# A change to a kernel

A Trainium2 kernel in raw Bass. Each change is traced through the code before it is run; then its result is given, and at the end why.

## The inputs

From the reference program:

~~~python
kernel_name = 'mk_conv_attn_hybrid_d2_conv_nchw512_r2_014330'
~~~

The reference program's inputs, by name, type and shape:

~~~text
x: float32 [8, 256, 32, 32]
L0_conv_gamma: float32 [1, 256, 1, 1]
L0_conv_w_qkv: float32 [768, 256]
L0_conv_w_out: float32 [256, 256]
L0_conv_cpb_w0: float32 [64, 2]
L0_conv_cpb_b0: float32 [64]
L0_conv_cpb_w1: float32 [64, 64]
L0_conv_cpb_b1: float32 [64]
L0_conv_cpb_w2: float32 [8, 64]
L0_conv_cpb_b2: float32 [8]
L1_attn_W: float32 [256, 768]
L1_attn_b: float32 [768]
L1_ffn_gate_weight: float32 [1, 256, 8]
L1_ffn_experts: float32 [8, 256, 256]
~~~

## The kernel

This version passes the check below. Parts that the changes do not touch are left out, as marked.

~~~python
import concourse.bass as bass
from concourse import mybir
from collections import namedtuple
from contextlib import ExitStack
W1S = 16.0
SLOW = 2.0 ** -6
def build(nc, x, gamma, wqkv, wout, w1q, b1cols, b1v, gatew, experts, relt, cw0, cb0, cw1, cb1, cw2, cb2,
          ident, rot, etab, out):
    F32, F16, U32 = mybir.dt.float32, mybir.dt.float16, mybir.dt.uint32
    ALU = mybir.AluOpType
    ACT = mybir.ActivationFunctionType
    AX = mybir.AxisListType
# ... lines 13 to 18 left out
    HG = H // G
# ... lines 20 to 35 left out
    KTU = NT
# ... lines 37 to 47 left out
    with ctx:
# ... lines 49 to 84 left out
        def token_phase(kind, rooms, early, tables):
            with ExitStack() as es:
# ... lines 87 to 178 left out
                with nc.Block() as block:
# ... lines 180 to 245 left out
                    def _(pe):
# ... lines 247 to 262 left out
                        for name in order:
# ... lines 264 to 274 left out
                            elif what == "tp":
# ... lines 276 to 284 left out
                            elif what == "bc":
# ... lines 286 to 289 left out
                            elif what == "qk":
# ... lines 291 to 308 left out
                    def _(act):
# ... lines 310 to 323 left out
                        for name in order:
# ... lines 325 to 330 left out
                            if what == "qk":
# ... lines 332 to 338 left out
                                elif w != 1:
# ... lines 340 to 344 left out
                            elif what == "v" and kind == 0:
# ... lines 346 to 350 left out
                            elif what == "v" and m == 0:
# ... lines 352 to 355 left out
                    def _(pool):
# ... lines 357 to 374 left out
                        for name in order:
# ... lines 376 to 384 left out
                            elif kind == 1 and what == "v" and m == 0:
                                turned_low(u, 1)
                    @block.vector
                    def _(dve):
# ... lines 389 to 395 left out
                        for name in order:
# ... lines 397 to 411 left out
                            elif what == "tp":
# ... lines 413 to 420 left out
                            elif what == "bc":
# ... lines 422 to 429 left out
                            elif what == "qk":
# ... lines 431 to 455 left out
                            elif kind == 1:
# ... lines 457 to 464 left out
        def attention_first():
            with ExitStack() as es:
# ... lines 467 to 482 left out
                sums = zf[:, o2:o2 + 2 * HG * CH].rearrange("p (r j n) -> p r j n", r=2, j=HG)
                acc = zf[:, o2 + 2 * HG * CH:o2 + 3 * HG * CH].rearrange("p (j n) -> p j n", j=HG)
# ... lines 485 to 500 left out
                MOVED = 1
                ADDS = KTU - 2 - MOVED
                STEPS = KTU - 1
                FIN, BACK = 2, 2
                def prob(n):
                    u, kt = divmod(n, KTU)
                    return sums[:, u % 2] if kt == 0 else ring[:, (u * STEPS + kt - 1) % PR]
                PIECES = 4
                sems = [ssem(n) for n in ("stk0", "stk1", "v_in0", "v_in1", "out_st", "m_in0", "m_in1", "fill",
                                          "max_full", "max_read", "full", "exps", "weighed", "acc_ok", "moved", "recd", "taken",
                                          "scaled", "hi", "fin")]
                (stk0, stk1, v_in0, v_in1, out_st, m_in0, m_in1, fill, max_full, max_read,
# ... lines 513 to 539 left out
                def max_products(pe, n, u, ms, max_ps=max_ps):
                    g, first = queries(u)
                    if ms[0] == MH:
                        pe.wait_ge(max_read, n)
                        nc.tensor.transpose(max_ps[n % len(max_ps)][0:HG * TT, 0:P], row_min[:], idf[:]).then_inc(max_full, 1)
# ... lines 545 to 547 left out
                    for c in range(NC):
                        for i, m in enumerate(ms):
# ... lines 550 to 554 left out
                            if c == NC - 1:
                                last.then_inc(max_full, 1)
                def max_reduce(dve, n, u, m, max_ps=max_ps):
                    g, first = queries(u)
                    dve.wait_ge(max_full, n + 1)
# ... lines 560 to 567 left out
                AHEAD_ = KTU + 2
# ... lines 569 to 571 left out
                first_jobs = [(0, 2 * i, 2 * i + 1) for i in range(MH // 2)] + [(0, MH)] + [
                    (1, *ms) for i in range(AHEAD_ - KTU) for ms in (EARLY[i], LATE[i]) if ms]
                early_jobs, late_jobs, job_at, jobs_done = [], [], {}, 0
                for n in range(NU * KTU + DEN + 1):
                    u, i = divmod(n + AHEAD_, KTU)
# ... lines 577 to 580 left out
                    if n % KTU == DEN and n >= KTU:
                        late_jobs[n].append((n // KTU - 1, "den"))
                    for job in early_jobs[n] + late_jobs[n]:
                        for m in job[1:]:
                            job_at[(job[0], m)] = jobs_done
# ... lines 586 to 612 left out
                with nc.Fori(0, B // NB) as i_:
                    with nc.Block() as block:
                        @block.sync
                        def _(sp):
# ... lines 617 to 622 left out
                            for u in range(NU):
# ... lines 624 to 631 left out
                                if u + 1 < NU:
                                    move_maxima(sp, u + 1, job_at[(u + 1, MH)] + 1)
# ... lines 634 to 643 left out
                        def _(pe):
# ... lines 645 to 665 left out
                            def do(jobs):
                                for job in jobs:
                                    u = job[0]
                                    if job[1] == "den":
                                        denominators(job_at[job], u)
# ... lines 671 to 674 left out
                                    max_products(pe, job_at[(u, job[1])], u, job[1:])
                            def weigh(n):
# ... lines 677 to 683 left out
                                for j in range(HG):
                                    last = nc.tensor.matmul(out_ps[j * D:(j + 1) * D, :],
                                                            V[:, q % 2, kt, j * D:(j + 1) * D],
                                                            prob(n)[:, j, :], start=(kt == 0), stop=(kt == KTU - 1),
                                                            skip_group_check=True)
                                last.then_inc(weighed, 1)
                            def denominators(n, u):
                                pe.wait_ge(max_read, n - 1)
                                if u < NU - 1:
                                    pe.wait_ge(acc_ok, ADDS * (u + 1))
                                    parts = [prob(KTU * u + KTU - 1), sums[:, u % 2]]
                                else:
                                    pe.wait_ge(moved, 16 * MOVED * (u + 1))
                                    pe.wait_ge(acc_ok, ADDS * (u + 1) - 2)
                                    parts = [sums[:, u % 2], prob(KTU * u + KTU - 1), prob(KTU * u + KTU - 2), acc]
                                for i, part in enumerate(parts):
                                    for j in range(HG):
                                        last = nc.tensor.matmul(max_ps[n % 2][j * D:(j + 1) * D, 0:CH], den_w[:], part[:, j, :],
                                                                start=(i == 0), stop=(i == len(parts) - 1),
                                                                skip_group_check=True)
                                last.then_inc(max_full, 1)
# ... lines 705 to 714 left out
                        def _(act):
# ... lines 716 to 720 left out
                            for s in range(NS_ + SU):
# ... lines 722 to 728 left out
                                if kt == 0 and j == 0 and u >= 2:
                                    act.wait_ge(max_full, job_at[(u - 2, "den")] + 1)
                                if kt >= 1 and j == 0 and u * STEPS + kt - 1 >= PR:
                                    u, kt = divmod(u * STEPS + kt - 1 - PR, STEPS)
                                    act.wait_ge(weighed, KTU * u + kt + 2)
                                    if kt < MOVED:
                                        act.wait_ge(moved, 16 * (MOVED * u + kt + 1))
                                    elif kt < STEPS - 1:
                                        act.wait_ge(acc_ok, ADDS * u + max(kt - MOVED, 1))
                                    else:
                                        act.wait_ge(max_full, job_at[(u, "den")] + 1)
                                act.wait_ge(full, s + 1)
                                nc.scalar.activation(prob(n)[:, head, :], score_ps[s % 3], ACT.Exp).then_inc(exps, 1)
                        @block.gpsimd
                        def _(pool):
# ... lines 744 to 754 left out
                            def move_tile(n):
                                u, kt = divmod(n, KTU)
                                pool.wait_ge(exps, HG * (n + 1))
                                if kt == 1:
                                    pool.wait_ge(weighed, KTU * u + 1)
                                if MOVED * u + kt >= 2:
                                    pool.wait_ge(moved, 16 * (MOVED * u + kt - 1))
                                nc.gpsimd.dma_start(sums[:, u % 2].rearrange("p j n -> p (j n)"), prob(n).rearrange("p j n -> p (j n)"),
                                                    accum_op=ALU.add).then_inc(moved, 16)
                            def add_tile(n):
                                u, kt = divmod(n, KTU)
                                first = kt == MOVED + 2
                                done = ADDS * u + kt - MOVED - 2
                                pool.wait_ge(exps, HG * (n + 1))
                                if done >= 1:
                                    pool.wait_ge(acc_ok, done)
                                nc.gpsimd.tensor_tensor(acc, prob(n - 1) if first else acc, prob(n), ALU.add).then_inc(acc_ok, 1)
                            def add_sums(u):
                                pool.wait_ge(moved, 16 * MOVED * (u + 1))
                                pool.wait_ge(acc_ok, ADDS * (u + 1) - 1)
                                nc.gpsimd.tensor_tensor(sums[:, u % 2], sums[:, u % 2], acc, ALU.add).then_inc(acc_ok, 1)
                            for n in range(NU * KTU):
                                u, kt = divmod(n, KTU)
                                if kt == 0 and u >= 1:
                                    add_sums(u - 1)
                                if kt == 1:
                                    move_tile(n)
                                if kt == FIN and u >= BACK:
                                    finish(u - BACK)
                                if MOVED + 2 <= kt < KTU - (1 if u < NU - 1 else 2):
                                    add_tile(n)
                            for u in range(NU - BACK, NU):
                                finish(u)
                        @block.vector
                        def _(dve):
                            def take_sums(n, u):
                                dve.wait_ge(max_full, n + 1)
                                if u >= 2:
                                    dve.wait_ge(scaled, u - 1)
                                nc.vector.tensor_copy(rec[:, u % 2, :], max_ps[n % 2][:, 0:CH]).then_inc(max_read, 1)
                            def reciprocal(u, piece):
                                dve.wait_ge(max_read, job_at[(u, "den")] + 1)
                                c = slice(piece * CH // PIECES, (piece + 1) * CH // PIECES)
                                nc.vector.reciprocal(rec[:, u % 2, c], rec[:, u % 2, c]).then_inc(recd, 1)
                            def do(jobs):
                                for job in jobs:
                                    for m in job[1:]:
                                        if m == "den":
                                            take_sums(job_at[job], job[0])
                                        else:
                                            max_reduce(dve, job_at[(job[0], m)], job[0], m)
                            for n in range(NU * KTU + DEN + 1 + PIECES):
                                if n < len(early_jobs):
                                    do(early_jobs[n])
                                u, piece = divmod(n - KTU - DEN - 1, KTU)
                                if u >= 0 and 0 <= piece < PIECES:
                                    reciprocal(u, piece)
                                if n < len(late_jobs):
                                    do(late_jobs[n])
                    reset(sems)
        def attention_keys_first():
            with ExitStack() as es:
                def ssem(name):
                    return es.enter_context(nc.semaphore(f"{name}_kf"))
                def tile(name, shape, dt):
                    return es.enter_context(nc.sbuf_tensor(f"{name}_kf", shape, dt))
                QHH, KHL = range(2)
                QL, KH1 = range(2)
                LAST = 2 * D - 1
                stacks = tile("stacks", [P, 2, 2, HG, N], F16)
                lows = tile("lows", [P, 2, 2, HG // 2, N], F16)
                V = tile("V", [P, 2, NT, C], F32)
                res_ = tile("res", [P, 2, KT, N], F32)
                row_min = tile("row_min", [P, HG * TT], F32)
                max_row = tile("max_row", [HG * TT, 2, P], F16)
                PR = 6
                o1, o2 = HG * CH * PR, HG * CH * (PR + 1)
                ring = zf[:, 0:o1].rearrange("p (r j n) -> p r j n", r=PR, j=HG)
                acc = zf[:, o1:o2].rearrange("p (j n) -> p j n", j=HG)
                sums = tile("sums", [P, 2, HG, CH], F32)
                rec = zf[:, o2:o2 + 2 * CH].rearrange("p (r n) -> p r n", r=2)
                oS = tile("oS", [P, 2, CH], F32)
                oN = tile("oN", [P, CH], F32)
                den_w = tile("den_w", [P, D], F32)
                max_ps = [PS[:, 2 * i:2 * i + 2, :].rearrange("p a n -> p (a n)") for i in range(2)]
                early_ps = [PS[:, 6:8, :].rearrange("p a n -> p (a n)")]
                score_ps = [PS[:, 4 + i, :] for i in range(3)]
                out_ps = PS[:, 7, :]
                UB = G * NC
                NU = NB * UB
                NG = NB * G
                SU = KTU * HG
                NS_ = NU * SU
                MH = HG * TT
# ... lines 849 to 856 stand in the diff
                    return sums[:, u % 2] if kt == 0 else ring[:, (u * STEPS + kt - 1) % PR]
                sems = [ssem(n) for n in ("stk0", "stk1", "v_in0", "v_in1", "x_in0", "x_in1", "out_st0", "out_st1", "m_in0",
                                          "m_in1", "emb_in", "high_in", "fill", "max_full", "max_read", "full", "exps", "weighed",
                                          "acc_ok", "moved", "recd", "taken", "scaled", "fin")]
                (stk0, stk1, v_in0, v_in1, x_in0, x_in1, out_st0, out_st1, m_in0, m_in1, emb_in, high_in, fill, max_full, max_read,
                 full, exps, weighed, acc_ok, moved, recd, taken, scaled, fin) = sems
                stk, v_in, x_in, out_st, m_in = (stk0, stk1), (v_in0, v_in1), (x_in0, x_in1), (out_st0, out_st1), (m_in0, m_in1)
                def load_group(sp, q, b, g):
                    src = batch(qk_dram[1], b)[:, g].rearrange("a s (j d) n -> d (a s) j n", d=D)
                    for r, s in ((0, 0), (1, 2), (2, 0), (3, 2)):
                        sp.dma_start(stacks[r * D:(r + 1) * D, q % 2, QHH], src[:, s]).then_inc(high_in if r == 3 else stk[q % 2], 16)
                    for h in range(2):
                        for first, st, s in ((0, QL, 1), (D, QL, 3), (0, KH1, 4)):
                            first += 2 * D * h
                            sp.dma_start(lows[first:first + D, q % 2, st], src[:, s, h:HG:2]).then_inc(stk[q % 2], 16)
                    for r, c, s in ((0, 0, 4), (2, 0, 5), (0, 1, 5), (2, 1, 4)):
                        keys = slice(c * CH, (c + 1) * CH)
                        sp.dma_start(stacks[r * D:(r + 1) * D, q % 2, KHL, :, keys], src[:, s, :, keys]).then_inc(stk[q % 2], 16)
                def load_rest(sp, q, b, g, loads):
                    src = batch(qk_dram[1], b)[:, g].rearrange("a s (j d) n -> d (a s) j n", d=D)
                    sp.wait_ge(high_in, 16 * loads)
                    sp.dma_start(stacks[4 * D - 1:4 * D, q % 2, QHH], src[D - 1:D, 3]).then_inc(stk[q % 2], 16)
                def load_values(sp, n, b):
                    sp.dma_start(V[:, n % 2], batch(v_dram[1], b).rearrange("a p t c -> (a p) t c")).then_inc(v_in[n % 2], 16)
                def load_residual(sp, n, b):
                    sp.dma_start(res_[:, n % 2], batch(x1_dram, b).rearrange("a p k n -> (a p) k n")).then_inc(x_in[n % 2], 16)
                def queries(u):
                    return (u // NC) % G, (u % NC) * CH
                def move_maxima(sp, u, jobs):
                    slot, first = queries(u)
                    sp.wait_ge(max_read, jobs)
                    for j in range(HG):
                        row = j % 2 * 2 * D + LAST
                        sp.dma_start(lows[row:row + 1, slot, QL, j // 2, first:first + CH].rearrange("p (t n) -> p t n", n=P),
                                     max_row[j * TT:(j + 1) * TT, u % 2, :]).then_inc(m_in[u % 2], 16)
                def max_product(pe, n, u, m, max_ps=max_ps):
                    slot, first = queries(u)
                    if m == MH:
                        pe.wait_ge(max_read, n)
                        nc.tensor.transpose(max_ps[n % len(max_ps)][0:HG * TT, 0:P], row_min[:], idf[:]).then_inc(max_full, 1)
                        return
                    if n >= len(max_ps):
                        pe.wait_ge(max_read, n + 1 - len(max_ps))
                    j, t = divmod(m, TT)
                    for c in range(NC):
                        half = slice(2 * D * c, 2 * D * (c + 1))
                        last = nc.tensor.matmul(max_ps[n % len(max_ps)][:, c * CH:(c + 1) * CH],
                                                stacks[half, slot, QHH, j, first + t * P:first + (t + 1) * P],
                                                stacks[half, slot, KHL, j, c * CH:(c + 1) * CH], start=True, stop=True)
                    last.then_inc(max_full, 1)
                def max_reduce(dve, n, u, m, max_ps=max_ps):
                    dve.wait_ge(max_full, n + 1)
                    if m < MH:
                        nc.vector.tensor_reduce(row_min[:, m:m + 1], max_ps[n % len(max_ps)], AX.X, ALU.min).then_inc(max_read, 1)
# ... lines 911 to 917 stand in the diff
                for n in range(NU * KTU):
                    u, i = divmod(n + AHEAD_, KTU)
                    step_jobs.append(([(u - 1, MH)] if i == 0 and u <= NU else []) +
                                     ([(u, 2 * i), (u, 2 * i + 1)] if u < NU else []))
                job_at, jobs_done = {}, 0
                for n in range(NU * KTU + DEN + 1):
                    if n >= KTU and n % KTU == DEN:
                        job_at[(n // KTU - 1, "den")] = jobs_done
                        jobs_done += 1
                    if n < NU * KTU:
                        for job in step_jobs[n]:
                            job_at[job] = jobs_done
                            jobs_done += 1
                def load_tables(sp):
                    for q in range(2):
                        for into, c, t in ((D, 0, 0), (3 * D, 0, 1), (D, 1, 2), (3 * D, 1, 3)):
                            sp.dma_start(stacks[into:into + D, q, KHL, :, c * CH:(c + 1) * CH],
                                         edram[t, :, c * CH:(c + 1) * CH].unsqueeze(1).broadcast_to([D, HG, CH])
                                         ).then_inc(emb_in, 16)
                        for into in (D, 3 * D):
                            sp.dma_start(lows[into:into + D, q, KH1],
                                         edram[4].unsqueeze(1).broadcast_to([D, HG // 2, N])).then_inc(emb_in, 16)
                def load_tokens(sp):
                    load_group(sp, 0, 0, 0)
                    load_values(sp, 0, 0)
                    load_rest(sp, 0, 0, 0, 1)
                def fill_rows(pool):
                    nc.gpsimd.memset(den_w[:], 1.0).then_inc(fill, 1)
                def first_product(pe, n, job):
                    if n == 0:
                        pe.wait_ge(emb_in, 16 * 12)
                        pe.wait_ge(stk0, LOADS)
                    max_product(pe, n, *job, early_ps)
                def first_reduce(dve, n, job):
                    max_reduce(dve, n, *job, early_ps)
                def first_move(sp):
                    sp.wait_ge(fill, 1)
                    move_maxima(sp, 0, MJ)
                def all_loaded(sp):
                    sp.wait_ge(stk0, LOADS)
                    sp.wait_ge(v_in0, 16)
                    sp.wait_ge(emb_in, 16 * 12)
                    sp.wait_ge(m_in0, 16 * HG)
                    sp.wait_ge(max_read, len(first_jobs))
                yield Early((zf, res_[:].rearrange("p r k n -> p (r k n)")), (), sems, first_jobs, 3, load_tables, load_tokens, fill_rows, first_product, first_reduce,
                            first_move, all_loaded)
                with nc.Fori(0, B // NB) as i_:
                    with nc.Block() as block:
                        @block.sync
                        def _(sp):
                            b0 = i_ * NB
                            load_residual(sp, 0, b0)
                            for u in range(NU):
                                q, bb = u // NC, u // UB
                                if u % NC == 0 and q + 1 < NG:
                                    if q >= 1:
                                        sp.wait_ge(full, u * SU)
                                    load_group(sp, q + 1, (b0 + (q + 1) // G) % B, (q + 1) % G)
                                if u % UB == 0 and bb + 1 < NB:
                                    if bb >= 1:
                                        sp.wait_ge(weighed, u * KTU)
                                    load_values(sp, bb + 1, (b0 + bb + 1) % B)
                                if u % NC == 0 and q + 1 < NG:
                                    load_rest(sp, q + 1, (b0 + (q + 1) // G) % B, (q + 1) % G, q + 1)
                                if u + 1 < NU:
                                    move_maxima(sp, u + 1, job_at[(u + 1, MH)] + 1)
                                if u % UB == 1:
                                    if bb >= 1:
                                        sp.wait_ge(fin, bb * UB)
                                        sp.dma_start(batch(t_dram, b0 + bb - 1).rearrange("a p k n -> (a p) k n"),
                                                     res_[:, (bb - 1) % 2]).then_inc(out_st[(bb - 1) % 2], 16)
                                        sp.wait_ge(out_st[(bb - 1) % 2], 16 * ((bb + 1) // 2))
                                    if bb + 1 < NB:
                                        load_residual(sp, bb + 1, b0 + bb + 1)
                            sp.wait_ge(fin, NU)
                            sp.dma_start(batch(t_dram, b0 + NB - 1).rearrange("a p k n -> (a p) k n"),
                                         res_[:, (NB - 1) % 2]).then_inc(out_st[(NB - 1) % 2], 16)
                            for n in range(2):
                                sp.wait_ge(out_st[n], 16 * (NB // 2))
                                sp.wait_ge(stk[n], LOADS * (NG // 2 - 1 + n))
                                sp.wait_ge(v_in[n], 16 * (NB // 2 - 1 + n))
                                sp.wait_ge(m_in[n], 16 * HG * (NU // 2 - 1 + n))
                        @block.tensor
                        def _(pe):
                            def scores(s):
                                u, (kt, j) = s // SU, divmod(s % SU, HG)
                                slot, first = queries(u)
                                if s % SU == 0 and u >= 1:
                                    pe.wait_ge(m_in[u % 2], 16 * HG * ((u + 1) // 2))
                                for i in range(2):
                                    if s + i >= 3:
                                        pe.wait_ge(exps, s + i - 2)
                                    nc.tensor.matmul(score_ps[(s + i) % 3], stacks[:, slot, KHL, j + i, kt * P:(kt + 1) * P],
                                                     stacks[:, slot, QHH, j + i, first:first + CH], start=True, stop=False,
                                                     skip_group_check=True)
                                for i in range(2):
                                    half = slice(2 * D * i, 2 * D * (i + 1))
                                    nc.tensor.matmul(score_ps[(s + i) % 3], lows[half, slot, KH1, j // 2, kt * P:(kt + 1) * P],
                                                     lows[half, slot, QL, j // 2, first:first + CH], start=False, stop=True,
                                                     skip_group_check=True).then_inc(full, 1)
                            def maxima(n):
                                for u, m in step_jobs[n]:
                                    if m == 0 and u % NC == 0:
                                        q = u // NC
                                        pe.wait_ge(stk[q % 2], LOADS * ((q + 1) // 2))
                                    max_product(pe, job_at[(u, m)], u, m)
                            def weigh(n):
                                u, kt = divmod(n, KTU)
                                g, bb = (u // NC) % G, u // UB
                                if kt == 0 and u % UB == 0 and bb >= 1:
                                    pe.wait_ge(v_in[bb % 2], 16 * ((bb + 1) // 2))
                                if kt == 0 and u >= 1:
                                    pe.wait_ge(taken, u)
                                pe.wait_ge(exps, HG * (n + 1))
                                for j in range(HG):
                                    last = nc.tensor.matmul(out_ps[j * D:(j + 1) * D, :],
                                                            V[:, bb % 2, kt, (g * HG + j) * D:(g * HG + j + 1) * D],
                                                            prob(n)[:, j, :], start=(kt == 0), stop=(kt == KTU - 1),
                                                            skip_group_check=True)
                                last.then_inc(weighed, 1)
                            def denominators(n, u):
# ... lines 1039 to 1049 stand in the diff
                                                                start=(i == 0), stop=(i == len(parts) - 1),
                                                                skip_group_check=True)
                                last.then_inc(max_full, 1)
                            for n in range(NU * KTU + DEN + 1):
                                if n < NU * KTU:
                                    scores(HG * n)
                                if 1 <= n <= NU * KTU:
                                    weigh(n - 1)
                                if n >= KTU and n % KTU == DEN:
                                    denominators(job_at[(n // KTU - 1, "den")], n // KTU - 1)
                                if n < NU * KTU:
                                    scores(HG * n + 2)
                                    maxima(n)
                        @block.scalar
                        def _(act):
                            def take(u):
                                act.wait_ge(weighed, KTU * (u + 1))
                                if u >= 2:
                                    act.wait_ge(scaled, u - 1)
                                nc.scalar.copy(oS[:, u % 2, :], out_ps).then_inc(taken, 1)
                            for s in range(NS_ + SU):
                                n, j = divmod(s, HG)
                                if n >= KTU and n % KTU == TAKE and j == 2:
                                    take(n // KTU - 1)
                                if s >= NS_:
                                    continue
                                u, kt = divmod(n, KTU)
                                if kt == 0 and j == 0 and u >= 2:
                                    act.wait_ge(max_full, job_at[(u - 2, "den")] + 1)
                                if kt >= 1 and j == 0 and u * STEPS + kt - 1 >= PR:
                                    u, kt = divmod(u * STEPS + kt - 1 - PR, STEPS)
# ... lines 1081 to 1090 stand in the diff
                        @block.gpsimd
                        def _(pool):
                            def finish(u):
                                bb, g = u // UB, (u // NC) % G
                                _, first = queries(u)
                                pool.wait_ge(taken, u + 1)
                                pool.wait_ge(recd, PIECES * (u + 1))
                                if u >= 1:
                                    pool.wait_ge(fin, u)
                                nc.gpsimd.tensor_tensor(oN[:], oS[:, u % 2, :], rec[:, u % 2, :], ALU.mult).then_inc(scaled, 1)
                                pool.wait_ge(x_in[bb % 2], 16 * (bb // 2 + 1))
                                pool.wait_ge(scaled, u + 1)
                                r = res_[:, bb % 2, g, first:first + CH]
                                nc.gpsimd.tensor_tensor(r, r, oN[:], ALU.add).then_inc(fin, 1)
                            def move_tile(n):
                                u, kt = divmod(n, KTU)
                                pool.wait_ge(exps, HG * (n + 1))
                                if kt == 1:
                                    pool.wait_ge(weighed, KTU * u + 1)
                                if MOVED * u + kt >= 2:
                                    pool.wait_ge(moved, 16 * (MOVED * u + kt - 1))
                                nc.gpsimd.dma_start(sums[:, u % 2].rearrange("p j n -> p (j n)"), prob(n).rearrange("p j n -> p (j n)"),
                                                    accum_op=ALU.add).then_inc(moved, 16)
                            def add_tile(n):
                                u, kt = divmod(n, KTU)
                                first = kt == MOVED + 2
                                done = ADDS * u + kt - MOVED - 2
                                pool.wait_ge(exps, HG * (n + 1))
                                if done >= 1:
                                    pool.wait_ge(acc_ok, done)
                                nc.gpsimd.tensor_tensor(acc, prob(n - 1) if first else acc, prob(n), ALU.add).then_inc(acc_ok, 1)
                            def add_sums(u):
                                pool.wait_ge(moved, 16 * MOVED * (u + 1))
                                pool.wait_ge(acc_ok, ADDS * (u + 1) - 1)
                                nc.gpsimd.tensor_tensor(sums[:, u % 2], sums[:, u % 2], acc, ALU.add).then_inc(acc_ok, 1)
                            for n in range(NU * KTU):
                                u, kt = divmod(n, KTU)
                                if kt == 0 and u >= 1:
                                    add_sums(u - 1)
                                if kt == 1:
# ... lines 1131 to 1137 stand in the diff
                        @block.vector
                        def _(dve):
                            def reciprocal(u, piece):
                                dve.wait_ge(max_read, job_at[(u, "den")] + 1)
                                c = slice(piece * CH // PIECES, (piece + 1) * CH // PIECES)
                                nc.vector.reciprocal(rec[:, u % 2, c], rec[:, u % 2, c]).then_inc(recd, 1)
                            def take_sums(n, u):
                                dve.wait_ge(max_full, n + 1)
                                if u >= 2:
                                    dve.wait_ge(scaled, u - 1)
                                nc.vector.tensor_copy(rec[:, u % 2, :], max_ps[n % 2][:, 0:CH]).then_inc(max_read, 1)
                            for n in range(NU * KTU + REC + PIECES):
                                u = n // KTU - 1
                                if u >= 0 and n % KTU == DEN:
                                    take_sums(job_at[(u, "den")], u)
                                u, piece = divmod(n - REC, KTU)
                                u -= 1
                                if n < NU * KTU:
                                    for u_, m in step_jobs[n]:
                                        max_reduce(dve, job_at[(u_, m)], u_, m)
                                if u >= 0 and 0 <= piece < PIECES:
                                    reciprocal(u, piece)
                    reset(sems)
        def setup(early):
            with ExitStack() as es:
                def ssem(name):
                    return es.enter_context(nc.semaphore(name))
                w_sum = KT * (3 * C + C + 3 * C)
                room, keys, queries = early.rooms[0], *early.scratch
                chunks, w_st = room[:, 0:4 * KT * CH], room[:, 4 * KT * CH:4 * KT * CH + w_sum + 256]
                rel = zf[0:2, 0:SIDE * SIDE]
                h0 = zf[0:64, SIDE * SIDE:2 * SIDE * SIDE]
                h1 = zf[0:64, 2 * SIDE * SIDE:3 * SIDE * SIDE]
                tab = queries[0:H, 0:SIDE * SIDE]
                mirrored = bass.AP(queries, SIDE * SIDE - 1, [[queries.shape[1], H], [-1, SIDE * SIDE]])
                m_high = zf[0:H, H * ZU * W // 2:H * ZU * W // 2 + SIDE * SIDE].bitcast(F16)[:, 0:SIDE * SIDE]
                m_low = zf[0:H, H * ZU * W // 2:H * ZU * W // 2 + SIDE * SIDE].bitcast(F16)[:, SIDE * SIDE:2 * SIDE * SIDE]
                tab_h = keys[0:H, 2 * N:4 * N].bitcast(F16)[:, 0:SIDE * SIDE]
                e_f = keys[0:D + 2, 0:N]
                e_p = keys[0:D + 2, N:2 * N].bitcast(F16).rearrange("p (s n) -> p s n", s=2)
                WL = []
                off = 0
                for src, dst, cols in ((wqkv, wqkv_p, 3 * C), (wout, wout_p, C), (w1q, w1_p, 3 * C)):
                    WL.append((src, dst, w_st[:, off:off + KT * cols].rearrange("p (k n) -> p k n", k=KT)))
                    off += KT * cols
                small = w_st[:, off:off + 256]
                c_w0, c_w1, c_w2 = small[0:2, 0:64], small[0:64, 64:128], small[0:64, 128:128 + H]
                c_b0, c_b1, c_b2 = small[0:64, 140:141], small[0:64, 141:142], small[0:H, 142:143]
                gam = small[:, 144:144 + KT]
                net_in, w_in, g_in, cst_in, e_in = (ssem(n) for n in ("net_in", "w_in", "g_in", "cst_in", "e_in"))
                net_mm, net_act, net_dve, tab_half = ssem("net_mm"), ssem("net_act"), ssem("net_dve"), ssem("tab_half")
                centring, g_scaled, w_mid, w_high, w_low = (ssem(n) for n in ("centring", "g_scaled", "w_mid", "w_high", "w_low"))
                first = 4 * KT * CH + w_sum + 256
                cen = room[:, first:first + 2 * P].rearrange("p (i n) -> p i n", i=2)
                WJ = []
                for n, cols in ((2, slice(0, C)), (2, slice(C, 3 * C)), (0, slice(0, CH)), (0, slice(CH, 3 * C))):
                    scale = -QS * W1S if n == 2 and cols.start == 0 else (WS, WS, W1S)[n]
                    for k in range(KT):
                        WJ.append((WL[n][1], WL[n][2], k, cols, scale, n == 0))
                tab_out, e_out, e_high, e_low, x_in = (ssem(n) for n in ("tab_out", "e_out", "e_high", "e_low", "x_in"))
                mir_high, mir_low, mir_out, win_out = (sem(n) for n in ("mir_high", "mir_low", "mir_out", "win_out"))
                BP = 4
                blk = ExitStack()
                block = blk.enter_context(nc.Block())
                @block.sync
                def _(sp):
                    for dst, src in ((rel, relt), (c_w0, cw0), (c_w1, cw1), (c_w2, cw2), (c_b0, cb0), (c_b1, cb1),
                                     (c_b2, cb2)):
                        sp.dma_start(dst, src).then_inc(net_in, 16)
                    sp.dma_start(idf[:], ident).then_inc(cst_in, 16)
                    sp.dma_start(gam, gamma).then_inc(g_in, 16)
                    for src, _, st in WL:
                        sp.dma_start(st, src.rearrange("(k p) n -> p k n", p=P)).then_inc(w_in, 16)
                    sp.dma_start(e_f, etab).then_inc(e_in, 16)
                    sp.dma_start(bcol[:], b1cols).then_inc(cst_in, 16)
                    sp.dma_start(bvb[:], b1v.partition_broadcast(P)).then_inc(cst_in, 16)
                    for u in range(4):
                        sp.dma_start(chunks[:, u * KT * CH:(u + 1) * KT * CH].rearrange("p (k n) -> p k n", k=KT),
                                     x[u // NC, :, u % NC * CH:(u % NC + 1) * CH].rearrange("(k p) n -> p k n", p=P)
                                     ).then_inc(x_in, 16)
# ... lines 1218 to 1824 left out
~~~

## The check

Each version is built for the chip and then run in the instruction-level simulator with its race detector on. The run must end, and the outputs must be finite and agree with the reference within bounds. A version can fail by a data race, a semaphore race, a deadlock, NaN or inf, wrong values, a read of memory that it has not written, or a refusal by the build. The simulator fills memory that was never written with NaN and refuses most reads of bytes that still belong to an earlier tile.

## Change 1, to the kernel above

~~~diff
--- before.py
+++ after.py
@@ -849,8 +849,8 @@
                 MJ = MH + 1
                 PIECES = 4
                 LOADS = 16 * 14
-                MOVED = 1
-                ADDS = KTU - 2 - MOVED
+                MOVED = 2
+                ADDS = KTU - 1 - MOVED
                 STEPS = KTU - 1
                 def prob(n):
                     u, kt = divmod(n, KTU)
@@ -911,7 +911,7 @@
                     else:
                         nc.vector.tensor_scalar(max_row[:, u % 2, :], max_ps[n % len(max_ps)][0:HG * TT, 0:P], -1.0 / (W1S * W1S), None,
                                                 ALU.mult).then_inc(max_read, 1)
-                AHEAD_ = KTU + 2
+                AHEAD_ = KTU + 3
                 DEN, REC, TAKE, FIN, BACK = 3, 4, 0, 2, 2
                 first_jobs = [(0, m) for m in range(MJ)] + [(1, m) for m in range(2 * (AHEAD_ - KTU))]
                 step_jobs = []
@@ -1039,11 +1039,11 @@
                                 pe.wait_ge(max_read, n - 1)
                                 if u < NU - 1:
                                     pe.wait_ge(acc_ok, ADDS * (u + 1))
-                                    parts = [prob(KTU * u + KTU - 1), sums[:, u % 2]]
+                                    parts = [sums[:, u % 2]]
                                 else:
                                     pe.wait_ge(moved, 16 * MOVED * (u + 1))
                                     pe.wait_ge(acc_ok, ADDS * (u + 1) - 2)
-                                    parts = [sums[:, u % 2], prob(KTU * u + KTU - 1), prob(KTU * u + KTU - 2), acc]
+                                    parts = [sums[:, u % 2], prob(KTU * u + KTU - 1), acc]
                                 for i, part_ in enumerate(parts):
                                     for j in range(HG):
                                         last = nc.tensor.matmul(max_ps[n % 2][j * D:(j + 1) * D, 0:CH], den_w[:], part_[:, j, :],
@@ -1081,10 +1081,8 @@
                                     act.wait_ge(weighed, KTU * u + kt + 2)
                                     if kt < MOVED:
                                         act.wait_ge(moved, 16 * (MOVED * u + kt + 1))
-                                    elif kt < STEPS - 1:
+                                    else:
                                         act.wait_ge(acc_ok, ADDS * u + max(kt - MOVED, 1))
-                                    else:
-                                        act.wait_ge(max_full, job_at[(u, "den")] + 1)
                                 act.wait_ge(full, s + 1)
                                 nc.scalar.activation(prob(n)[:, j, :], score_ps[s % 3], ACT.Exp,
                                                      scale=-1.0 / (W1S * W1S)).then_inc(exps, 1)
@@ -1131,7 +1129,9 @@
                                     move_tile(n)
                                 if kt == FIN and u >= BACK:
                                     finish(u - BACK)
-                                if MOVED + 2 <= kt < KTU - (1 if u < NU - 1 else 2):
+                                if kt == MOVED + 1:
+                                    move_tile(n - 1)
+                                if MOVED + 2 <= kt < KTU - (0 if u < NU - 1 else 1):
                                     add_tile(n)
                             for u in range(NU - BACK, NU):
                                 finish(u)
~~~

### Trace

**Step 1. The hunks, in order.**
- Hunk 1: `MOVED` 1→2, `ADDS` `KTU - 2 - MOVED`→`KTU - 1 - MOVED`. Touches semaphores `moved`, `acc_ok` and every test on them.
- Hunk 2: `AHEAD_` `KTU + 2`→`KTU + 3`. Touches `first_jobs`, `step_jobs`, `job_at`, and through them `max_ps`, `early_ps`, `row_min`, `max_row`.
- Hunk 3: `denominators` reads only `sums` for ordinary units; for the last one it drops `prob(KTU * u + KTU - 2)`.
- Hunk 4: the ACT wait before reuse of a ring slot loses its `max_full` branch.
- Hunk 5: Pool gains `move_tile(n - 1)` at `kt == MOVED + 1`, and `add_tile` runs one `kt` longer.

All of it lies in `attention_keys_first`; `attention_first` keeps its own constants.

**Step 2. Sizes.** `scores(HG * n)` and `scores(HG * n + 2)` each handle two heads, so HG = 4. `step_jobs` covers `(u, 2 * i), (u, 2 * i + 1)` for i in 0..KTU-1, which must cover MH = HG·TT. With TT = 4, MH = 16 and KTU = 8; NC = 2 then. ADDS was 8-2-1 = 5 and is 8-1-2 = 5. STEPS = 7, PR = 6. `max_product` unpacks `slot` from `(u // NC) % G` against a two-slot tile, which fits G = 2, UB = 4.

**Step 3. Is every tile counted once in the denominator?** Ordinary unit: kt 0 is in `sums`. `kt == 1` gives `move_tile(n)`, kt 1. `kt == MOVED + 1` = 3 gives `move_tile(n - 1)`, kt 2. `first = kt == MOVED + 2` = 4 adds tiles 3 and 4 into `acc`; kt 5, 6, 7 follow, as the bound is `KTU - 0`. That is four adds, then `add_sums`: five increments, equal to ADDS. `sums` holds tiles 0 to 7, and `parts = [sums[:, u % 2]]` is complete, with `start` and `stop` both true on that single part.

Last unit: the bound is 7, so kt 4, 5, 6 put tiles 3..6 in `acc`. `parts` holds sums (0..2), tile 7, `acc`. Three increments are made, and the wait is 5·NU-2 = 5(NU-1)+3. The counts agree.

**Step 4. Can two accumulating DMAs meet on `sums`?** The Trainium skill's DMA page says an accumulate's read and write are not held together, so an overlapping one is lost. The line is `if MOVED * u + kt >= 2: pool.wait_ge(moved, 16 * (MOVED * u + kt - 1))`. For u=0: kt 1 gives 1, no wait; kt 2 waits for 16. For u=1: kt 1 waits for 32, kt 2 for 48. Each DMA is issued only after the full count of its predecessor, so no partial increments of two DMAs mix in `moved`.

**Step 5. Does the kt 2 move lack the `weighed` wait?** It is guarded by `if kt == 1`. PE's read of `sums` as `prob` of kt 0 must precede any write. Move kt 1 waits `weighed` ≥ 8u+1, and move kt 2 is later on the same queue and waits on the earlier move. The source tile is covered by `exps` ≥ 4(n'+1). `add_sums(u)` waits `moved` ≥ 32(u+1), so it follows both moves. Closed.

**Step 6. The `acc` chain.** `done = ADDS * u + kt - MOVED - 2`: u=0, kt 4 gives 0; kt 5 gives 1; kt 7 gives 3. `add_sums(0)` waits 5-1 = 4. At u=1, kt 4, done = 5, so the overwrite of `acc` follows `add_sums(0)`, which made increment 5. In the last unit nothing overwrites `acc` before PE reads it.

**Step 7. Ring reuse on ACT.** Slot index r = 7u+kt-1 replaces r-6, and `divmod(r-6, 7)` gives u' and k = real kt - 1.
- Real kt 1: `moved` ≥ 16(2u'+1), its own move. Real kt 2: 16(2u'+2), correct.
- Real kt 3: k=2, `max(0,1)` = 1, the first add, which reads tiles 3 and 4. Real kt 4: k=3 gives 1.
- Real kt 5, 6, 7: 2, 3, 4. The add at kt 7 is the fourth. The removed `max_full` wait protected PE's denominator read of tile 7, which no longer happens outside the last unit.
- Last unit: its largest r is 7·NU-1, whose victim is 7(NU-1), k=0, a moved tile. So its missing fourth add is never awaited, and its tile 7 is not overwritten.

`weighed` ≥ 8u'+k+2 still covers PE's reads in `weigh`.

**Step 8. Reads in `denominators`.** Ordinary unit: `acc_ok` ≥ 5(u+1) is `add_sums(u)`. ACT rewrites `sums[u % 2]` in unit u+2 after `max_full` ≥ `job_at[(u, "den")] + 1`. Last unit: `moved` ≥ 32·NU covers the DMAs, and tile 7 was awaited by `weigh` through `exps` earlier on PE.

**Step 9. Can the new waits form a cycle?** PE at n=11 (u=0 denominators) waits `acc_ok` 5. Pool reaches `add_sums(0)` after the kt 7 add, which needs `exps` 32, from scores at n=7. ACT at (0,7) needs `moved` 16: Pool's kt 1 move needs `weighed` 1, given by PE at n=1. ACT at (1,1) needs `moved` 32: Pool's kt 3 step needs `exps` 12 and the earlier move. ACT at (1,6) reuses tile 7 of unit 0 and needs `acc_ok` 4. None leads to later work. A middle unit adds `finish(u - 2)` at kt 2, which needs `taken` and `recd` of two units before; those come at unit u-1. No cycle.

**Step 10. Job schedule with AHEAD_ = 11.** `first_jobs` holds (0, 0..16) and (1, 0..5): 23 jobs. At n=0 `divmod(11, 8)` = (1, 3) gives (1,6), (1,7): contiguous. (1,MH) falls at n=5 with (2,0). (NU-1,MH) falls at n=8NU-11, and later i=0 steps are excluded by `u <= NU`. The den job is ordered before step jobs at n%8 = 3 in `job_at`, on PE and on DVE alike.

**Step 11. Is earlier data available?** Product (u,0) with u even runs at n=8u-11. For u=2, n=5, it waits `stk1`, loaded at SP's unit 0. For u=4, n=21, SP issues that load after `full` ≥ 64, met by scores through n=15; SP's preceding `move_maxima(2)` needs (2,MH), at n=13. For u=8, n=53, SP has waited for `fin` ≥ 4 at its u=5, produced by Pool at n=42, and for `full` at n=47. No cycle.

**Step 12. `max_row` and `lows`.** (u,MH) writes `max_row[:, u % 2]` after its transpose at n=8u-3. For u of 3 and more PE passed the `m_in` wait for unit u-2 at n=8(u-2), so the earlier DMA has finished reading; for u=2 `all_loaded` waited for it through `m_in0`. `load_group` also writes row LAST of `lows`; the move follows it because PE waited on `stk` before the products. `row_min` is rewritten by (u+1,0) only after `max_full`, which follows the transpose in PE order.

**Step 13. The unseen place.** `Early(..., first_jobs, 3, ...)` has 23 jobs instead of 21, and `all_loaded` waits for `len(first_jobs)`. How the token phase spreads them is in lines left out; nothing printed shows that the count must be a multiple of three.

**Step 14. Forecast.** Counts, ring reuse and ordering all close. The riskiest new access is the second accumulating DMA into `sums`, closed by `pool.wait_ge(moved, 16 * (MOVED * u + kt - 1))`. The remaining doubt is the left-out scheduling of the early jobs. A pass is expected.

Verdict before the run: it passes the check (chance of passing: 86 in 100).

### Result

The version passed the check.

## Why change 1 passed

A near version deadlocked:

~~~text
DeadlockException: Deadlock detected!
simulate(): machine quiescent with 40 timeline(s) still parked — deadlock:
  Core 0: PE waits for PL, PL waits for DVE, DVE waits for PE.
  The program has branches, so an instruction said to be still to come may never run.
  Core 0: PE is stuck at I-27329 (Matmult, kernel.py:1049): acc_ok_kf (Sem195) is 157 and must be >= 158. PL I-29964 (Te
~~~

From that version to this one:

~~~diff
--- before.py
+++ after.py
@@ -1044,5 +1044,5 @@
                                     pe.wait_ge(moved, 16 * MOVED * (u + 1))
                                     pe.wait_ge(acc_ok, ADDS * (u + 1) - 2)
-                                    parts = [sums[:, u % 2], prob(KTU * u + KTU - 1), prob(KTU * u + KTU - 2), acc]
+                                    parts = [sums[:, u % 2], prob(KTU * u + KTU - 1), acc]
                                 for i, part_ in enumerate(parts):
                                     for j in range(HG):
@@ -1132,5 +1132,5 @@
                                 if kt == MOVED + 1:
                                     move_tile(n - 1)
-                                if MOVED + 2 <= kt < KTU - (0 if u < NU - 1 else 2):
+                                if MOVED + 2 <= kt < KTU - (0 if u < NU - 1 else 1):
                                     add_tile(n)
                             for u in range(NU - BACK, NU):
~~~

It could most easily have broken in the last unit's count of `acc_ok`. `denominators` waits there for `ADDS * (u + 1) - 2`. With KTU = 8 and `MOVED = 2`, `ADDS` is 5, so the wait asks for three adds in that unit, which has no `add_sums`. `if MOVED + 2 <= kt < KTU - (0 if u < NU - 1 else 1):` runs `add_tile` at kt 4, 5 and 6: tiles 3 to 6 in `acc`, three increments. `parts = [sums[:, u % 2], prob(KTU * u + KTU - 1), acc]` then holds tiles 0 to 2, tile 7 and tiles 3 to 6, each once.

The near version stopped one add earlier, at kt 4 and 5, and read tile 6 directly instead. Its parts still covered all tiles, but only two increments came. The message shows exactly that: `acc_ok_kf` is 157 and must be 158, which fits 5·32 - 2 with NU = 32. Pool was likely in a final `finish`, waiting for `recd` from the vector engine, which waits for `max_full` of the denominator product that PE could not start.

The rule comes from the code: a semaphore wait must not ask for more increments than its producers can issue without that wait being met.

On a chip. No chip run of this version is shown, and a pass in the simulator leaves that open.

The trace in hindsight. The forecast was right. Step 3 decided it: it counted three increments in the last unit against the wait 5·NU - 2, the very place where the near version fell one short. Step 2 inferred KTU = 8, TT = 4 and G = 2 from the loops, since the definitions of `NT` (to which `KTU` is set), `TT` and `G` are left out; the message's 157 and 158 agree with `ADDS` = 5 and NU = 32. Step 13 rested on left-out lines, and the pass settles in the simulator its doubt about 23 early jobs.

To carry over. When tiles move between an accumulating chain and direct reads, recount for the last, shortened unit both the tiles summed and the semaphore increments against the wait, since a right sum can still leave the wait one short.
